# A change to a kernel

A Trainium2 kernel in Tile for eight cores. Each change is traced through the code before it is run; then its result is given, and at the end why.

## The inputs

From the reference program:

~~~python
kernel_name = 'mk_audio_tower_d1_tok_audfeat768_r4_2f3e78'
~~~

The reference program's inputs, by name, type and shape, before any split over the cores:

~~~text
x: bfloat16 [4, 750, 192]
L0_tok_gamma: bfloat16 [192]
L0_tok_beta: bfloat16 [192]
L0_tok_w: bfloat16 [192]
L0_tok_b: bfloat16 [1]
L0_attn_Wq: bfloat16 [192, 192]
L0_attn_Wk: bfloat16 [192, 192]
L0_attn_Wv: bfloat16 [192, 192]
L0_attn_Wproj: bfloat16 [192, 192]
L0_ffn_Wg: bfloat16 [192, 8]
L0_ffn_W1: bfloat16 [8, 192, 768]
L0_ffn_b1: bfloat16 [8, 768]
L0_ffn_W2: bfloat16 [8, 768, 192]
L0_ffn_b2: bfloat16 [8, 192]
~~~

## The kernel

This version passes the check below.

~~~python
import contextlib
import numpy as np
import ml_dtypes
import concourse.bass as bass
import concourse.tile as tile
from concourse import mybir
F32 = mybir.dt.float32
BF = mybir.dt.bfloat16
F16 = mybir.dt.float16
U32 = mybir.dt.uint32
OP = mybir.AluOpType
ACTF = mybir.ActivationFunctionType
NB, N, D, KEEP = 4, 750, 192, 525
PT, NCH = 125, 6
NH, HD = 12, 16
C = 528
Q = 264
E, DF, NM = 8, 768, 6
DG = D + 16
class Half:
    def __init__(self, name, j0, n, T, chunks):
        self.name, self.j0, self.n, self.T, self.TP, self.chunks = name, j0, n, T, n // T, chunks
HA = Half("A", 0, 128, 1, (0, 1))
HB = Half("B", 128, 136, 2, (2, 3, 4))
def input_shard_spec():
    return {"x": (("core_a", "core_b"), None, None)}
def _consts():
    bf = ml_dtypes.bfloat16
    fold = np.zeros((128, 128), np.float32)
    for k in range(128):
        for m in range(128):
            if k // 32 == m // 32 and k % 16 == m % 16:
                fold[k, m] = 1
    i2 = np.concatenate([np.eye(64), np.eye(64)], 0).astype(np.float32)
    perm = np.zeros((192, 384), np.float32)
    for h in range(NH):
        base = (h // 4) * 128 + (h % 4) * 32
        for d in range(HD):
            perm[h * 16 + d, base + d] = 1
            if d % 2 == 0:
                perm[h * 16 + d + 1, base + 16 + d] = -1
            else:
                perm[h * 16 + d - 1, base + 16 + d] = 1
    permk = np.zeros((128, 768), np.float32)
    permk[:96, :384] = perm[:96]
    permk[:96, 384:] = perm[96:]
    sel = np.zeros((128, 1024), np.float32)
    for e in range(8):
        sel[e, 128 * e:128 * e + 128] = 1
    io8 = np.tile(np.arange(8, dtype=np.float32)[None], (128, 1))
    cb = np.concatenate([permk, fold, i2, sel, io8], 1).astype(bf)
    tab = np.zeros((8, 128, 592), np.float16)
    cs = np.zeros((8, 128, C), np.float32)
    freq = 1.0 / 10000.0 ** (np.arange(8, dtype=np.float32) / 8)
    for pid in range(8):
        h = pid % 2
        pos = np.arange(C) ^ h
        tab[pid, :, :C] = pos
        tab[pid, :, C:] = pos[:128, None] <= (2 * np.arange(64) + h)[None, :]
        ang = pos[None, :].astype(np.float32) * freq[:, None].astype(np.float32)
        for s in range(4):
            for d in range(16):
                cs[pid, 32 * s + d] = np.cos(ang[d // 2])
                cs[pid, 32 * s + 16 + d] = np.sin(ang[d // 2])
    return cb, tab, cs
def weave(*plan):
    for gen, k in plan:
        i = 0
        while k is None or i < k:
            if next(gen, "end") == "end":
                break
            i += 1
def run(gen):
    for _ in gen:
        pass
def kernel(tc, ins, outs):
    nc = tc.nc
    out = outs[0]
    cb_np, tab_np, cs_np = _consts()
    d_cb = nc.inline_tensor(cb_np, name="cst_bf")
    d_tab = nc.inline_tensor(tab_np, name="cst_tab")
    d_cs = nc.inline_tensor(cs_np, name="cst_cs")
    MM = nc.tensor.matmul
    st = contextlib.ExitStack()
    with st:
        con = st.enter_context(tc.sbuf_pool(name="con", bufs=1))
        wk = st.enter_context(tc.sbuf_pool(name="wk", bufs=1))
        ps = st.enter_context(tc.psum_pool(name="ps", bufs=1))
        def sbank(p, name):
            return ps.tile([p, 512], F32, name=name, tag="s", bufs=4)
        def bank(p, name, tag):
            return ps.tile([p, 512], F32, name=name, tag=tag, bufs=1)
        everyA = con.tile([HA.TP, 8, D], BF, name="everyA")
        everyB = con.tile([HB.TP, 2, 8, D], BF, name="everyB")
        xg = con.tile([PT, NCH, DG], BF, name="xg")
        x = xg[:, :, 0:D]
        xsrc = ins["x"][0].rearrange("(c p) d -> p c d", p=PT)
        nc.sync.dma_start(out=x[:, 0:3, :], in_=xsrc[:, 0:3, :])
        nc.scalar.dma_start(out=x[:, 3:6, :], in_=xsrc[:, 3:6, :])
        gcol = con.tile([96, 2, 2], BF, name="gcol")
        nc.sync.dma_start(out=gcol[:, 0, :], in_=ins["L0_tok_gamma"][:].rearrange("(k p) -> p k", p=96))
        nc.sync.dma_start(out=gcol[:, 1, :], in_=ins["L0_tok_w"][:].rearrange("(k p) -> p k", p=96))
        wgn = con.tile([96, 2, 8], BF, name="wgn")
        nc.sync.dma_start(out=wgn[:], in_=ins["L0_ffn_Wg"][:, :].rearrange("(k p) e -> p k e", p=96))
        pid = nc.sync.partition_id()
        cb = con.tile([128, cb_np.shape[1]], BF, name="cb")
        wqkv = {}
        for nm in ("Wk", "Wq", "Wv", "Wproj"):
            wqkv[nm] = con.tile([96, 2, D], BF, name=nm)
        def wload(nm):
            nc.sync.dma_start(out=wqkv[nm][:], in_=ins["L0_attn_" + nm][:, :].rearrange("(k p) d -> p k d", p=96))
        wload("Wk")
        nc.sync.dma_start(out=cb[:], in_=d_cb[:, :])
        tab = con.tile([128, 592], F16, name="tab")
        nc.sync.dma_start(out=tab[:], in_=d_tab[bass.ds(pid, 1), :, :].rearrange("a p f -> (a p) f"))
        wload("Wq")
        wload("Wv")
        cs = con.tile([128, C], F32, name="cs")
        nc.sync.dma_start(out=cs[:], in_=d_cs[bass.ds(pid, 1), :, :].rearrange("a p f -> (a p) f"))
        wload("Wproj")
        b2s = con.tile([8, D], BF, name="b2s")
        nc.sync.dma_start(out=b2s[:], in_=ins["L0_ffn_b2"][:, :])
        w1a = con.tile([128, E, DF], BF, name="w1a")
        w1b = con.tile([65, E, DF], BF, name="w1b")
        w2 = con.tile([128, E, NM, D], BF, name="w2")
        nc.sync.dma_start(out=w1b[64:65, :, :], in_=ins["L0_ffn_b1"][:, :].unsqueeze(0))
        for g in range(4):
            es = slice(2 * g, 2 * g + 2)
            nc.sync.dma_start(out=w1a[:, es, :], in_=ins["L0_ffn_W1"][es, 0:128, :].rearrange("e p f -> p e f"))
            nc.sync.dma_start(out=w1b[0:64, es, :], in_=ins["L0_ffn_W1"][es, 128:192, :].rearrange("e p f -> p e f"))
            for e in (2 * g, 2 * g + 1):
                nc.sync.dma_start(out=w2[:, e, :, :], in_=ins["L0_ffn_W2"][e].rearrange("(m p) d -> p m d", p=128))
        perm = cb[:96, 0:768].rearrange("p (k f) -> p k f", k=2)
        fold = cb[:, 768:896]
        i2 = cb[:, 896:960]
        sel = cb[0:8, 960:1984]
        iota8 = cb[:, 1984:1992]
        iota = tab[:PT, 0:C]
        mask = tab[:, C:C + 64]
        ident = con.tile([128, 128], BF, name="ident")
        nc.gpsimd.memset(ident[:], 0.0)
        nc.gpsimd.affine_select(out=ident[:], in_=ident[:], pattern=[[1, 128]], compare_op=OP.not_equal,
                                fill=1.0, base=0, channel_multiplier=-1)
        warm = con.tile([1, 8], F32, name="warm")
        nc.vector.memset(warm[:], 0.0)
        nc.scalar.activation(out=warm[:], in_=warm[:], func=ACTF.Erf)
        dummy = con.tile([128, 512], BF, name="dummy")
        nc.vector.memset(dummy[:], 0.0)
        onesb = con.tile([128, 128], BF, name="onesb")
        nc.vector.memset(onesb[:], 1.0)
        mones = con.tile([PT, 1], BF, name="mones")
        nc.vector.memset(mones[:], -1.0)
        mhalf = con.tile([128, NCH], F32, name="mhalf")
        nc.vector.memset(mhalf[:], -0.5)
        identf = con.tile([PT, PT], F32, name="identf")
        nc.gpsimd.tensor_copy(out=identf[:], in_=ident[:PT, :PT])
        rbase = con.tile([PT, NCH], F32, name="rbase")
        nc.gpsimd.iota(rbase[:], pattern=[[PT, NCH]], base=0, channel_multiplier=1, allow_small_or_imprecise_dtypes=True)
        vx = con.tile([128, 5, NH, 32], BF, name="vx")
        xn2s = {}
        for H in (HA, HB):
            xn2s[H] = con.tile([H.TP, H.T, 256], BF, name="xn2" + H.name)
        front = tc.manual_schedule(engines={mybir.EngineType.PE, mybir.EngineType.Activation, mybir.EngineType.DVE, mybir.EngineType.Pool})
        front.__enter__()
        pw = bank(128, "pwarm", "z")
        def busy(k):
            for _ in range(k):
                MM(pw[:], lhsT=dummy[:, 0:128], rhs=dummy[:], start=True, stop=True)
        busy(5)
        def heat(p, k, w=512):
            for _ in range(k):
                MM(p[:, 0:w], lhsT=dummy[:, 0:p.shape[0]], rhs=dummy[:, 0:w], start=True, stop=True)
        xt = con.tile([96, 2, N], BF, name="xt")
        gw32 = wk.tile([96, 2], F32, name="gw32")
        gwr = wk.tile([96, 2, 2], BF, name="gwr")
        bst = wk.tile([PT, NCH, 6], F32, name="bst")
        mv = wk.tile([PT, NCH, 2], F32, name="mv")
        for hf in range(2):
            p = [sbank(96, "pxt") for _ in range(2)]
            for c in range(3):
                for io in range(2):
                    MM(p[io][:, PT * c:PT * c + PT], lhsT=x[:, 3 * hf + c, 96 * io:96 * io + 96], rhs=ident[:PT, :PT], start=True, stop=True)
            for io in range(2):
                nc.scalar.copy(out=xt[:, io, 375 * hf:375 * hf + 375], in_=p[io][:, 0:375])
            for c in range(3):
                nc.vector.bn_stats(out=bst[:, 3 * hf + c, :], in_=x[:, 3 * hf + c, :])
            if hf == 0:
                nc.vector.tensor_tensor(out=gw32[:], in0=gcol[:, 0, :], in1=gcol[:, 1, :], op=OP.mult)
                nc.vector.tensor_copy(out=gwr[:, :, 0], in_=gw32[:])
                nc.vector.tensor_tensor(out=gwr[:, :, 1], in0=gw32[:], in1=gwr[:, :, 0], op=OP.subtract)
            busy(2)
        for c in range(NCH):
            nc.vector.bn_aggr(out=mv[:, c, :], in_=bst[:, c, :])
        pd = bank(PT, "pd", "m")
        for c in [NCH] + list(range(NCH)):
            for io in range(2):
                l = xt[:, io, PT * c:PT * c + PT] if c < NCH else onesb[:96, 0:PT]
                MM(pd[:, 2 * c:2 * c + 2], lhsT=l, rhs=gwr[:, io, :], start=(io == 0), stop=(io == 1))
        busy(4)
        ve = wk.tile([PT, NCH], F32, name="ve")
        nc.vector.tensor_scalar(out=ve[:], in0=mv[:, :, 1], scalar1=1e-5, scalar2=None, op0=OP.add)
        rv = wk.tile([PT, NCH], F32, name="rv")
        nc.vector.reciprocal(out=rv[:], in_=ve[:])
        dcp = wk.tile([PT, NCH + 1, 2], F32, name="dcp")
        nc.vector.tensor_copy(out=dcp[:].rearrange("p a b -> p (a b)"), in_=pd[:, 0:14])
        ds = wk.tile([PT, NCH + 1], F32, name="ds")
        nc.vector.tensor_tensor(out=ds[:], in0=dcp[:, :, 0], in1=dcp[:, :, 1], op=OP.add)
        nd = wk.tile([PT, NCH], F32, name="nd")
        nc.vector.scalar_tensor_tensor(out=nd[:], in0=mv[:, :, 0], scalar=ds[:, NCH:NCH + 1], in1=ds[:, 0:NCH], op0=OP.mult, op1=OP.subtract)
        dr = wk.tile([PT, NCH], F32, name="dr")
        nc.vector.scalar_tensor_tensor(out=dr[:], in0=nd[:], scalar=-1.0, in1=rv[:], op0=OP.mult, op1=OP.mult)
        ab = wk.tile([PT, NCH], F32, name="ab")
        nc.vector.scalar_tensor_tensor(out=ab[:], in0=nd[:], scalar=-1.0, in1=nd[:], op0=OP.mult, op1=OP.max)
        key = wk.tile([PT, NCH], F32, name="key")
        nc.vector.tensor_tensor(out=key[:], in0=ab[:], in1=dr[:], op=OP.mult)
        nkey = wk.tile([PT, NCH], F32, name="nkey")
        nc.vector.tensor_scalar(out=nkey[:], in0=key[:], scalar1=-1.0, scalar2=None, op0=OP.mult)
        def split(dst, src):
            nc.vector.tensor_copy(out=dst[:, :, 0:8], in_=src)
            nc.vector.tensor_tensor(out=dst[:, :, 8:16], in0=src, in1=dst[:, :, 0:8], op=OP.subtract)
        pg = bank(96, "pg", "Y")
        for k in range(2):
            MM(pg[:, 0:8], lhsT=onesb[:96, 0:96], rhs=wgn[:, k, :], start=(k == 0), stop=(k == 1))
        wgc = wk.tile([96, 2, 8], F32, name="wgc")
        nc.vector.scalar_tensor_tensor(out=wgc[:], in0=pg[:, 0:8].unsqueeze(1).to_broadcast([96, 2, 8]), scalar=-1.0 / D, in1=wgn[:], op0=OP.mult, op1=OP.add)
        wgh = wk.tile([96, 2, 16], BF, name="wgh")
        split(wgh, wgc[:])
        wpt = con.tile([96, 2, DG], BF, name="wpt")
        rstd = wk.tile([PT, NCH], F32, name="rstd")
        nc.gpsimd.tensor_tensor(out=rstd[:], in0=ve[:], in1=mhalf[:PT, :], op=OP.pow)
        nmr = wk.tile([PT, NCH], F32, name="nmr")
        nc.gpsimd.tensor_tensor(out=nmr[:], in0=mv[:, :, 0], in1=rstd[:], op=OP.mult)
        nc.gpsimd.tensor_scalar(out=nmr[:], in0=nmr[:], scalar1=-1.0, scalar2=None, op0=OP.mult)
        nc.gpsimd.memset(vx[:], 1.0)
        kps = [sbank(PT, "kps") for _ in range(2)]
        kv = [k[:].rearrange("p (c b) -> p c b", b=128)[:, :, 0:PT] for k in kps]
        for c in reversed(range(NCH)):
            MM(kv[c // 4][:, c % 4, :], lhsT=key[:, c:c + 1].to_broadcast([PT, PT]), rhs=identf[:], start=True, stop=True)
        sbc = wk.tile([PT, NCH, PT], F32, name="sbc")
        xn = con.tile([PT, NCH, D], BF, name="xn")
        def norm(c):
            nc.scalar.activation(out=xn[:, c, :], in_=x[:, c, :], func=ACTF.Identity, bias=nmr[:, c:c + 1], scale=rstd[:, c:c + 1])
        norm(0)
        nc.scalar.copy(out=sbc[:, 4:6, :], in_=kv[1][:, 0:2, :])
        norm(1)
        nc.scalar.copy(out=sbc[:, 0:4, :], in_=kv[0])
        G = wk.tile([PT, NCH, NCH, PT], BF, name="G")
        U = wk.tile([PT, NCH, PT], BF, name="U")
        acc = wk.tile([PT, NCH], F32, name="acc")
        for c in reversed(range(NCH)):
            nc.vector.tensor_scalar(out=G[:, c, c:NCH, :], in0=sbc[:, c:NCH, :], scalar1=key[:, c:c + 1], scalar2=0.0,
                                    op0=OP.is_gt, op1=OP.add, accum_out=acc[:, c:c + 1])
        for lo in (3, 0):
            for c in range(lo, lo + 3):
                nc.scalar.activation(out=U[:, c, :], in_=sbc[:, c, :], func=ACTF.Sign, bias=nkey[:, c:c + 1])
            nc.scalar.activation(out=U[:, lo:lo + 3, :], in_=U[:, lo:lo + 3, :], func=ACTF.Square)
            nc.gpsimd.affine_select(out=U[:, lo:lo + 3, :], in_=U[:, lo:lo + 3, :], pattern=[[0, 3], [1, PT]], compare_op=OP.is_gt, fill=0.0, base=0, channel_multiplier=-1)
        for c in range(2, NCH):
            norm(c)
        for H in (HA, HB):
            nc.gpsimd.memset(xn2s[H][:, :, 192:193], 1.0)
            nc.gpsimd.memset(xn2s[H][:, :, 193:256], 0.0)
        def stack_w(nm):
            w = wqkv[nm]
            p = [sbank(96, "pw") for _ in range(2)]
            o = con.tile([96, 2, 384], BF, name="st" + nm)
            for io in range(2):
                for k in range(2):
                    MM(p[io][:, 0:384], lhsT=w[:, k, 96 * io:96 * io + 96], rhs=perm[:, k, :], start=(k == 0), stop=(k == 1))
                nc.scalar.copy(out=o[:, io, :], in_=p[io][:, 0:384])
            return o
        def transpose_w(nm, o, tag):
            p = bank(96, "pt" + nm, tag)
            for io in range(2):
                for k in range(2):
                    MM(p[:, 192 * io + 96 * k:192 * io + 96 * k + 96], lhsT=wqkv[nm][:, k, 96 * io:96 * io + 96], rhs=ident[:96, :96], start=True, stop=True)
            nc.scalar.copy(out=o, in_=p[:, 0:384].rearrange("p (a b) -> p a b", a=2))
        wks = stack_w("Wk")
        wqs = stack_w("Wq")
        wvt = con.tile([96, 2, D], BF, name="wvt")
        transpose_w("Wv", wvt[:], "h")
        transpose_w("Wproj", wpt[:, :, 0:D], "Y")
        pr = bank(PT, "pr", "m")
        for k in range(2):
            for ko in range(2):
                MM(pr[:96, 32 + 16 * k:48 + 16 * k], lhsT=wqkv["Wproj"][:, ko, 96 * k:96 * k + 96], rhs=wgh[:, ko, :], start=(ko == 0), stop=(ko == 1))
        for c in range(NCH):
            for io in range(2):
                MM(pr[:, 128 + 16 * c:144 + 16 * c], lhsT=xt[:, io, PT * c:PT * c + PT], rhs=wgh[:, io, :], start=(io == 0), stop=(io == 1))
        first = True
        for c in reversed(range(NCH)):
            for c2 in range(c + 1, NCH):
                MM(pr[:, c2:c2 + 1], lhsT=G[:, c, c2, :], rhs=mones[:], start=first, stop=False, skip_group_check=True)
                first = False
            if c == 1:
                busy(1)
                for cc_ in (3, 4, 5, 0, 1, 2):
                    MM(pr[:, cc_:cc_ + 1], lhsT=U[:, cc_, :], rhs=mones[:], start=False, stop=False, skip_group_check=True)
            elif c:
                busy(1 if c > 3 else 2 if c == 2 else 1)
        busy(2)
        rb = wk.tile([PT, NCH], F32, name="rb")
        nc.vector.tensor_tensor(out=rb[:], in0=acc[:], in1=rbase[:], op=OP.add)
        rank = wk.tile([PT, NCH], F32, name="rank")
        nc.vector.tensor_tensor(out=rank[:], in0=pr[:, 0:NCH], in1=rb[:], op=OP.add)
        P = con.tile([PT, NCH, C], BF, name="P")
        for lo, hi in ((0, 256), (256, C)):
            for c in range(NCH):
                nc.vector.tensor_scalar(out=P[:, c, lo:hi], in0=iota[:, lo:hi], scalar1=rank[:, c:c + 1], scalar2=None, op0=OP.is_equal)
        front.__exit__(None, None, None)
        xnt = con.tile([96, 2, C], BF, name="xnt")
        kt = con.tile([128, 3, C], BF, name="kt")
        qt = con.tile([128, 3, Q], BF, name="qt")
        def permute(H):
            c0, nc_ = 2 * H.j0, 2 * H.n
            if H is HA:
                p = [sbank(96, "px") for _ in range(2)]
                for c in range(NCH):
                    for io in range(2):
                        MM(p[io][:, 0:nc_], lhsT=xn[:, c, 96 * io:96 * io + 96], rhs=P[:, c, c0:c0 + nc_], start=(c == 0), stop=(c == NCH - 1))
                nc.scalar.copy(out=xnt[:, 0, c0:c0 + nc_], in_=p[0][:, 0:nc_])
                nc.scalar.copy(out=xnt[:, 1, c0:c0 + nc_], in_=p[1][:, 0:nc_])
                heat(bank(128, "heat", "z"), 2)
                return
            p = [bank(96, "px", "m"), bank(96, "px", "h")]
            for io in range(2):
                for c in range(NCH):
                    MM(p[io][:, 0:nc_], lhsT=xn[:, c, 96 * io:96 * io + 96], rhs=P[:, c, c0:c0 + nc_], start=(c == 0), stop=(c == NCH - 1))
                    if c == 2:
                        yield
                nc.scalar.copy(out=xnt[:, io, c0:c0 + nc_], in_=p[io][:, 0:nc_])
                yield
        def qkv(H):
            c0, nc_, n = 2 * H.j0, 2 * H.n, H.n
            p = sbank(128, "pqa")
            for j in range(3):
                for io in range(2):
                    MM(p[:, n * j:n * j + n], lhsT=wqs[:, io, 128 * j:128 * j + 128], rhs=xnt[:, io, c0:c0 + nc_:2], start=(io == 0), stop=(io == 1))
            qa = wk.tile([128, 3, n], BF, name="qa", tag="qa", bufs=2)
            nc.vector.tensor_tensor(out=qa[:], in0=p[:, 0:3 * n].rearrange("p (a b) -> p a b", a=3),
                                    in1=cs[:, c0:c0 + nc_:2].unsqueeze(1).to_broadcast([128, 3, n]), op=OP.mult)
            yield
            for j in range(3):
                p = sbank(128, "pk")
                for io in range(2):
                    MM(p[:, 0:nc_], lhsT=wks[:, io, 128 * j:128 * j + 128], rhs=xnt[:, io, c0:c0 + nc_], start=(io == 0), stop=(io == 1))
                nc.vector.tensor_tensor(out=kt[:, j, c0:c0 + nc_], in0=p[:, 0:nc_], in1=cs[:, c0:c0 + nc_], op=OP.mult)
            yield
            pf = bank(128, "pq", "z")
            MM(pf[:, 0:3 * n], lhsT=fold, rhs=qa[:].rearrange("p a b -> p (a b)"), start=True, stop=True)
            nc.scalar.copy(out=qt[:, :, H.j0:H.j0 + n], in_=pf[:, 0:3 * n].rearrange("p (a b) -> p a b", a=3))
            yield
            pv = bank(128, "pvv", "z")
            for i, c in enumerate(H.chunks[:2]):
                for io in range(2):
                    MM(pv[:, D * i:D * i + D], lhsT=xnt[:, io, 128 * c:128 * c + 128], rhs=wvt[:, io, :], start=(io == 0), stop=(io == 1))
            for i, c in enumerate(H.chunks[:2]):
                nc.scalar.copy(out=vx[:, c, :, 0:16], in_=pv[:, D * i:D * i + D].rearrange("p (h d) -> p h d", h=NH))
            if len(H.chunks) > 2:
                pv = bank(128, "pv4", "z")
                for io in range(2):
                    MM(pv[0:16, 0:D], lhsT=xnt[:, io, 512:528], rhs=wvt[:, io, :], start=(io == 0), stop=(io == 1))
                nc.scalar.copy(out=vx[0:16, 4, :, 0:16], in_=pv[0:16, 0:D].rearrange("p (h d) -> p h d", h=NH))
            yield
        def router_terms():
            wpg = wk.tile([96, 2, 8], F32, name="wpg")
            nc.vector.reduce_sum(out=wpg[:], in_=pr[:96, 32:64].rearrange("p (k s e) -> p k e s", k=2, s=2), axis=mybir.AxisListType.X)
            split(wpt[:, :, D:DG], wpg[:])
            xwg = wk.tile([PT, NCH, 8], F32, name="xwg")
            nc.vector.reduce_sum(out=xwg[:], in_=pr[:, 128:224].rearrange("p (k s e) -> p k e s", k=NCH, s=2), axis=mybir.AxisListType.X)
            split(xg[:, :, D:DG], xwg[:])
        def attention(H, S):
            n = H.n
            last = H.chunks[-1]
            todo = [(c, sp) for c in range(last + 1) for sp in range(2)]
            def geo(c):
                q0 = max(H.j0, 64 * c)
                return q0, H.j0 + n - q0, (128 if c < 4 else 16)
            def weights(c, sp):
                q0, m, nk = geo(c)
                p = [sbank(128, "psc") for _ in range(2)]
                for j in range(3):
                    for s in range(2):
                        r = 32 * (2 * sp + s)
                        MM(p[s][:nk, j * m:j * m + m], lhsT=kt[r:r + 32, j, 128 * c:128 * c + nk], rhs=qt[r:r + 32, j, q0:q0 + m], start=True, stop=True)
                ws = []
                dg = min(64, m) if 64 * c >= H.j0 else 0
                for s in range(2):
                    w32 = wk.tile([128, 3, m], F32, name="w32", tag="w32", bufs=4)
                    nc.scalar.activation(out=w32[:nk].rearrange("p a b -> p (a b)"), in_=p[s][:nk, 0:3 * m], func=ACTF.Erf, scale=0.25)
                    w = wk.tile([128, 3, m], BF, name="w", tag="w", bufs=8)
                    if dg:
                        nc.vector.scalar_tensor_tensor(out=w[:nk, :, 0:dg], in0=w32[:nk, :, 0:dg], scalar=1.0,
                                                       in1=mask[:nk, 0:dg].unsqueeze(1).to_broadcast([nk, 3, dg]), op0=OP.add, op1=OP.mult)
                    if m > dg:
                        nc.vector.tensor_scalar(out=w[:nk, :, dg:m], in0=w32[:nk, :, dg:m], scalar1=1.0, scalar2=None, op0=OP.add)
                    ws.append(w)
                return ws
            def av(c, sp, ws):
                if "Y" not in S:
                    S["Y"] = bank(128, "Y", "Y")
                Y = S["Y"]
                q0, m, nk = geo(c)
                for j in range(3):
                    for s in range(2):
                        sl = 2 * sp + s
                        MM(Y[32 * sl:32 * sl + 32, j * n + q0 - H.j0:j * n + n], lhsT=vx[:nk, c, 4 * j + sl, :], rhs=ws[s][:nk, j, :],
                           start=(c == 0 and j == 0), stop=(c == last), tile_position=(0, 32 * sl), skip_group_check=True)
            held = []
            def score():
                if todo:
                    held.append((*todo[0], weights(*todo[0])))
                    todo.pop(0)
            def mix():
                if held:
                    av(*held.pop(0))
            return score, mix
        def chain_begin(H, S):
            T, TP = H.T, H.TP
            h = bank(TP, "hps", "h")
            S["h"] = h
            for t in range(T):
                for c in range(NCH):
                    a = 2 * (H.j0 + t)
                    MM(h[:, DG * t:DG * t + DG], lhsT=P[:, c, a:a + 2 * T * (TP - 1) + 1:2 * T], rhs=xg[:, c, :],
                       start=(t == 0 and c == 0), stop=False, skip_group_check=True)
        def chain(H, S, heats):
            T, TP, n, nm = H.T, H.TP, H.n, H.name
            Y = S["Y"]
            ysb = wk.tile([128, 3, n], BF, name="ysb" + nm)
            nc.scalar.copy(out=ysb[:].rearrange("p a b -> p (a b)"), in_=Y[:, 0:3 * n])
            yield
            pt = [bank(TP, "pty", "m" if t == 0 else "Y") for t in range(T)]
            heat(pt[0], heats[0])
            for t in range(T):
                for j in range(3):
                    MM(pt[t][:, 128 * j:128 * j + 128], lhsT=ysb[:, j, t::T], rhs=ident[:], start=True, stop=True)
            den = wk.tile([TP, T, NH], F32, name="den" + nm)
            pv = [pt[t][:, 0:384].rearrange("p (h x) -> p h x", x=32) for t in range(T)]
            for t in range(T):
                nc.vector.tensor_scalar(out=den[:, t, :], in0=pv[t][:, :, 16], scalar1=1e-6, scalar2=None, op0=OP.max)
            rec = wk.tile([TP, T, NH], F32, name="rec" + nm)
            nc.vector.reciprocal(out=rec[:], in_=den[:])
            yn = wk.tile([TP, T, D], BF, name="yn" + nm)
            for t in range(T):
                nc.vector.tensor_tensor(out=yn[:, t, :].rearrange("p (h d) -> p h d", h=NH), in0=pv[t][:, :, 0:16],
                                        in1=rec[:, t, :].unsqueeze(2).to_broadcast([TP, NH, 16]), op=OP.mult)
            yield
            p = bank(96, "pyt", "m")
            heat(p, heats[1])
            for k in range(2):
                for t in range(T):
                    o = n * k + TP * t
                    MM(p[:, o:o + TP], lhsT=yn[:, t, 96 * k:96 * k + 96], rhs=ident[:TP, :TP], start=True, stop=True)
            yt = wk.tile([96, 2, n], BF, name="yt" + nm)
            nc.scalar.copy(out=yt[:].rearrange("p a b -> p (a b)"), in_=p[:, 0:2 * n])
            yield
            h = S["h"]
            for t in range(T):
                for k in range(2):
                    MM(h[:, DG * t:DG * t + DG], lhsT=yt[:, k, TP * t:TP * t + TP], rhs=wpt[:, k, :], start=False, stop=(k == 1), skip_group_check=True)
            bs = wk.tile([TP, T, 6], F32, name="bs" + nm)
            mv2 = wk.tile([TP, T, 2], F32, name="mv2" + nm)
            for t in range(T):
                nc.vector.bn_stats(out=bs[:, t, :], in_=h[:, DG * t:DG * t + D])
            for t in range(T):
                nc.vector.bn_aggr(out=mv2[:, t, :], in_=bs[:, t, :])
            ve2 = wk.tile([TP, T], F32, name="ve2" + nm)
            nc.vector.tensor_scalar(out=ve2[:], in0=mv2[:, :, 1], scalar1=1e-5, scalar2=None, op0=OP.add)
            rs2 = wk.tile([TP, T], F32, name="rs2" + nm)
            nc.gpsimd.tensor_tensor(out=rs2[:], in0=ve2[:], in1=mhalf[:TP, 0:T], op=OP.pow)
            hv = h[:, 0:DG * T].rearrange("p (t c) -> p t c", t=T)
            lg = wk.tile([TP, T, 8], F32, name="lg" + nm)
            nc.vector.reduce_sum(out=lg[:], in_=hv[:, :, D:DG].rearrange("p t (s e) -> p t e s", s=2), axis=mybir.AxisListType.X)
            m8 = wk.tile([TP, T, 8], F32, name="m8" + nm)
            ix = wk.tile([TP, T, 8], U32, name="ix" + nm)
            for t in range(T):
                nc.vector.max(out=m8[:, t, :], in_=lg[:, t, :])
            for t in range(T):
                nc.vector.max_index(out=ix[:, t, :], in_max=m8[:, t, :], in_values=lg[:, t, :])
            df = wk.tile([TP, T], F32, name="df" + nm)
            nc.vector.tensor_tensor(out=df[:], in0=m8[:, :, 0], in1=m8[:, :, 1], op=OP.subtract)
            ixf = wk.tile([TP, T, 2], F32, name="ixf" + nm)
            nc.vector.tensor_copy(out=ixf[:], in_=ix[:, :, 0:2])
            dz = wk.tile([TP, T], F32, name="dz" + nm)
            nc.vector.tensor_tensor(out=dz[:], in0=df[:], in1=rs2[:], op=OP.mult)
            sg = wk.tile([TP, 2, T], F32, name="sg" + nm)
            nc.scalar.activation(out=sg[:, 0, :], in_=dz[:], func=ACTF.Sigmoid)
            nc.scalar.activation(out=sg[:, 1, :], in_=dz[:], func=ACTF.Sigmoid, scale=-1.0)
            xn2 = xn2s[H]
            for t in range(T):
                nc.vector.tensor_scalar(out=xn2[:, t, 0:192], in0=h[:, DG * t:DG * t + D], scalar1=mv2[:, t, 0:1], scalar2=rs2[:, t:t + 1], op0=OP.subtract, op1=OP.mult)
            cwa = wk.tile([TP, 2, T, 8], F32, name="cwa" + nm)
            cw = wk.tile([TP, T, 8], BF, name="cw" + nm)
            for t in range(T):
                for i in range(2):
                    nc.vector.tensor_scalar(out=cwa[:, i, t, :], in0=iota8[:TP, :], scalar1=ixf[:, t, i:i + 1], scalar2=sg[:, i, t:t + 1], op0=OP.is_equal, op1=OP.mult)
            nc.vector.tensor_tensor(out=cw[:], in0=cwa[:, 0], in1=cwa[:, 1], op=OP.add)
            hsb = con.tile([TP, T, D], F32, name="hsb" + nm)
            S["hsb"] = hsb
            nc.scalar.copy(out=hsb[:], in_=hv[:, :, 0:D])
            yield
            p = bank(128, "pa", "m")
            heat(p, heats[2])
            for i in range(2):
                for t in range(T):
                    o = n * i + TP * t
                    MM(p[:, o:o + TP], lhsT=xn2[:, t, 128 * i:128 * i + 128], rhs=ident[:TP, :TP], start=True, stop=True)
            xab = con.tile([128, 2, n], BF, name="xab" + nm)
            S["xab"] = xab
            nc.scalar.copy(out=xab[:].rearrange("p a b -> p (a b)"), in_=p[:, 0:2 * n])
            yield
            p = bank(8, "pct", "m")
            heat(p, heats[3])
            for t in range(T):
                MM(p[:, TP * t:TP * t + TP], lhsT=cw[:, t, :], rhs=ident[:TP, :TP], start=True, stop=True)
            cwt = con.tile([8, n], BF, name="cwt" + nm)
            S["cwt"] = cwt
            nc.vector.tensor_copy(out=cwt[:], in_=p[:, 0:n])
            yield
            cbc = con.tile([128, E, n], BF, name="cbc" + nm)
            xe = con.tile([128, E, 2, n], BF, name="xe" + nm)
            S["xe"] = xe
            def weigh(e):
                eng = nc.vector if e % 2 == 0 else nc.gpsimd
                eng.tensor_tensor(out=xe[:, e], in0=xab[:], in1=cbc[:, e, :].unsqueeze(1).to_broadcast([128, 2, n]), op=OP.mult)
            for e0 in (0, 3, 6):
                es = range(e0, min(e0 + 3, E))
                p = bank(128, "pcb", "m")
                for e in es:
                    MM(p[:, n * (e - e0):n * (e - e0 + 1)], lhsT=sel[:, 128 * e:128 * e + 128], rhs=cwt[:], start=True, stop=True)
                nc.scalar.copy(out=cbc[:, e0:e0 + len(es), :].rearrange("p a b -> p (a b)"), in_=p[:, 0:n * len(es)])
                for e in es:
                    weigh(e)
                yield
        def moe(H, S):
            T, TP, n, nm = H.T, H.TP, H.n, H.name
            xe, cwt, hsb = (S[k] for k in ("xe", "cwt", "hsb"))
            z = bank(128, "z", "z")
            hT = {}
            def up(e):
                p = [sbank(128, "hp") for _ in range(2)]
                h = wk.tile([128, NM, n], BF, name="hT", tag="hT", bufs=3)
                for m in range(NM):
                    for k in range(2):
                        for c in range(2):
                            w = (w1a if k == 0 else w1b)[:, e, 128 * m + 64 * c:128 * m + 64 * c + 64]
                            r = xe[:, e, 0, :] if k == 0 else xe[0:65, e, 1, :]
                            MM(p[m // 3][64 * c:64 * c + 64, n * (m % 3):n * (m % 3) + n], lhsT=w, rhs=r, start=(m % 3 == 0 and k == 0), stop=(k == 1),
                               tile_position=(0, 64 * c), skip_group_check=True)
                nc.scalar.activation(out=h[:, 0:3, :].rearrange("p a b -> p (a b)"), in_=p[0][:, 0:3 * n], func=ACTF.Relu)
                nc.vector.tensor_scalar(out=h[:, 3:6, :].rearrange("p a b -> p (a b)"), in0=p[1][:, 0:3 * n], scalar1=0.0, scalar2=None, op0=OP.max)
                hT[e] = h
            def down(e):
                h = hT[e]
                for g in range(0, NM, 2):
                    for m, d in ((g, 0), (g, 1), (g + 1, 0), (g + 1, 1), (g, 2), (g + 1, 2)):
                        o = 64 * (d if d < 2 else m % 2)
                        zz = z[o:o + 64, 0:n] if d < 2 else z[o:o + 64, n:2 * n]
                        MM(zz, lhsT=w2[:, e, m, 64 * d:64 * d + 64], rhs=h[:, m, :], start=(e == 0 and m == 0 and d < 2), stop=False,
                           tile_position=(0, o), skip_group_check=True)
            up(0)
            yield
            for e in range(1, E):
                up(e)
                yield
                down(e - 1)
                yield
            down(E - 1)
            for d in range(3):
                o = 64 * (d % 2)
                zz = z[o:o + 64, 0:n] if d < 2 else z[o:o + 64, n:2 * n]
                MM(zz, lhsT=b2s[:, 64 * d:64 * d + 64], rhs=cwt[:], start=False, stop=True, tile_position=(0, o), skip_group_check=True)
            yield
            zs = wk.tile([128, 2, n], BF, name="zs" + nm)
            nc.scalar.copy(out=zs[:, 0, :], in_=z[:, 0:n])
            nc.vector.tensor_copy(out=zs[:, 1, :], in_=z[:, n:2 * n])
            fin = con.tile([TP, T, D], BF, name="fin" + nm)
            p = bank(TP, "pf", "m")
            for t in range(T):
                MM(p[:, D * t:D * t + 128], lhsT=zs[:, 0, TP * t:TP * t + TP], rhs=ident[:], start=True, stop=True)
                MM(p[:, D * t + 128:D * t + 192], lhsT=zs[:, 1, TP * t:TP * t + TP], rhs=i2, start=True, stop=True)
            nc.vector.tensor_tensor(out=fin[:].rearrange("p a b -> p (a b)"), in0=p[:, 0:D * T], in1=hsb[:].rearrange("p a b -> p (a b)"), op=OP.add)
            S["fin"] = fin
            yield
        with tc.collective(replica_groups=[list(range(8))], shared_outs=[everyA[:], everyB[:]], sems=2) as cc:
            SA, SB = {}, {}
            middle = tc.manual_schedule(engines={mybir.EngineType.PE})
            middle.__enter__()
            run(permute(HA))
            pB, qA, qB = permute(HB), qkv(HA), qkv(HB)
            def go(*gens):
                for g in gens:
                    if callable(g):
                        g()
                    else:
                        next(g, None)
            PA, VA = attention(HA, SA)
            PB, VB = attention(HB, SB)
            cA, cB = chain(HA, SA, (0, 0, 0, 0)), chain(HB, SB, (0, 0, 0, 0))
            mA = moe(HA, SA)
            go(qA, qA, pB, pB, qA, pB, pB, PA, qA, qB, PA, qB, VA, PA, qB, VA, PA, qB, VA, VA)
            go(cA)
            router_terms()
            hz = bank(128, "heatz", "z")
            def hot(k):
                return lambda: heat(hz, k)
            chain_begin(HA, SA)
            go(PB, cA, PB, hot(2), cA, VB, cA, PB, VB, hot(2), PB, VB, hot(1), cA, lambda: chain_begin(HB, SB), cA, hot(1), PB, VB, cA, hot(2), PB, VB, cA, hot(3))
            go(PB, VB, cA, hot(2), mA, PB, VB, mA, PB, VB, mA, VB, mA, VB, cB, mA)
            for _ in range(12):
                go(mA, cB)
            run(cB)
            run(mA)
            inc = cc.remote_dma_broadcast_einops(everyA[:], SA["fin"][:, 0, :], remote_sem=cc.sems[0], repeat="R p f -> S p R f")
            mb = moe(HB, SB)
            for _ in range(6):
                next(mb)
            cc.wait_inc(cc.sems[0], inc, acquire=[everyA[:]])
            nc.sync.dma_start(out=out[:, 0:256, :].rearrange("b (p h) d -> p b (h d)", h=2), in_=everyA[:].rearrange("p (b h) d -> p b (h d)", h=2))
            run(mb)
            inc = 0
            for t in range(2):
                inc += cc.remote_dma_broadcast_einops(everyB[:, t], SB["fin"][:, t, :], remote_sem=cc.sems[1], repeat="R p f -> S p R f")
            middle.__exit__(None, None, None)
            cc.wait_inc(cc.sems[1], inc, acquire=[everyB[:]])
        for t in range(2):
            eng = nc.sync if t == 0 else nc.scalar
            eng.dma_start(out=out[:, 256:524, :].rearrange("b (p t h) d -> t p b (h d)", t=2, h=2)[t], in_=everyB[0:67, t].rearrange("p (b h) d -> p b (h d)", h=2))
        nc.sync.dma_start(out=out[:, 524, :].unsqueeze(0), in_=everyB[67:68, 0, 0:8:2, :])
~~~

## The check

Each version is built for the chip and then run in the instruction-level simulator with its race detector on. The run must end, and the outputs must be finite and agree with the reference within bounds. A version can fail by a data race, a semaphore race, a deadlock, NaN or inf, wrong values, a read of memory that it has not written, or a refusal by the build. The simulator fills memory that was never written with NaN and refuses most reads of bytes that still belong to an earlier tile. Tile gives a tile its slot at its first write; tiles of one tag take their slots in the order in which the code first writes them, while other ready work may be reordered; a deadlock over slots is found when the kernel is built.

## Change 1, to the kernel above

~~~diff
--- before.py
+++ after.py
@@ -350,14 +350,14 @@
             MM(pf[:, 0:3 * n], lhsT=fold, rhs=qa[:].rearrange("p a b -> p (a b)"), start=True, stop=True)
             nc.scalar.copy(out=qt[:, :, H.j0:H.j0 + n], in_=pf[:, 0:3 * n].rearrange("p (a b) -> p a b", a=3))
             yield
-            pv = bank(128, "pvv", "z")
+            pv = bank(128, "pvv", "Y" if H is HA else "m")
             for i, c in enumerate(H.chunks[:2]):
                 for io in range(2):
                     MM(pv[:, D * i:D * i + D], lhsT=xnt[:, io, 128 * c:128 * c + 128], rhs=wvt[:, io, :], start=(io == 0), stop=(io == 1))
             for i, c in enumerate(H.chunks[:2]):
                 nc.scalar.copy(out=vx[:, c, :, 0:16], in_=pv[:, D * i:D * i + D].rearrange("p (h d) -> p h d", h=NH))
             if len(H.chunks) > 2:
-                pv = bank(128, "pv4", "z")
+                pv = bank(128, "pv4", "h")
                 for io in range(2):
                     MM(pv[0:16, 0:D], lhsT=xnt[:, io, 512:528], rhs=wvt[:, io, :], start=(io == 0), stop=(io == 1))
                 nc.scalar.copy(out=vx[0:16, 4, :, 0:16], in_=pv[0:16, 0:D].rearrange("p (h d) -> p h d", h=NH))
@@ -396,24 +396,25 @@
                         nc.vector.tensor_scalar(out=w[:nk, :, dg:m], in0=w32[:nk, :, dg:m], scalar1=1.0, scalar2=None, op0=OP.add)
                     ws.append(w)
                 return ws
-            def av(c, sp, ws):
+            def av(c, ws):
                 if "Y" not in S:
                     S["Y"] = bank(128, "Y", "Y")
                 Y = S["Y"]
                 q0, m, nk = geo(c)
                 for j in range(3):
-                    for s in range(2):
-                        sl = 2 * sp + s
-                        MM(Y[32 * sl:32 * sl + 32, j * n + q0 - H.j0:j * n + n], lhsT=vx[:nk, c, 4 * j + sl, :], rhs=ws[s][:nk, j, :],
+                    for sl in range(4):
+                        MM(Y[32 * sl:32 * sl + 32, j * n + q0 - H.j0:j * n + n], lhsT=vx[:nk, c, 4 * j + sl, :], rhs=ws[sl][:nk, j, :],
                            start=(c == 0 and j == 0), stop=(c == last), tile_position=(0, 32 * sl), skip_group_check=True)
             held = []
             def score():
                 if todo:
-                    held.append((*todo[0], weights(*todo[0])))
-                    todo.pop(0)
+                    c, sp = todo.pop(0)
+                    held.append(weights(c, sp))
+            done = []
             def mix():
-                if held:
-                    av(*held.pop(0))
+                if len(held) >= 2:
+                    av(len(done), held.pop(0) + held.pop(0))
+                    done.append(1)
             return score, mix
         def chain_begin(H, S):
             T, TP = H.T, H.TP
@@ -599,17 +600,16 @@
             PB, VB = attention(HB, SB)
             cA, cB = chain(HA, SA, (0, 0, 0, 0)), chain(HB, SB, (0, 0, 0, 0))
             mA = moe(HA, SA)
-            go(qA, qA, pB, pB, qA, pB, pB, PA, qA, qB, PA, qB, VA, PA, qB, VA, PA, qB, VA, VA)
+            go(qA, qA, pB, pB, qA, pB, pB, PA, qA, qB, PA, qB, VA, PA, PA, qB, VA)
             go(cA)
             router_terms()
             hz = bank(128, "heatz", "z")
             def hot(k):
                 return lambda: heat(hz, k)
             chain_begin(HA, SA)
-            go(PB, cA, PB, hot(2), cA, VB, cA, PB, VB, hot(2), PB, VB, hot(1), cA, lambda: chain_begin(HB, SB), cA, hot(1), PB, VB, cA, hot(2), PB, VB, cA, hot(3))
-            go(PB, VB, cA, hot(2), mA, PB, VB, mA, PB, VB, mA, VB, mA, VB, cB, mA)
-            for _ in range(12):
-                go(mA, cB)
+            go(qB, cA, PB, PB, cA, hot(1), cA, PB, VB, PB, hot(2), cA, cA, PB, VB, cA, PB, hot(1), cA, VB, PB, hot(2), mA)
+            go(cA, mA, PB, mA, VB, PB, mA, PB, mA, VB, mA, VB)
+            go(cB, mA, lambda: chain_begin(HB, SB), cB, mA, mA, cB, mA, cB, mA, mA, mA, cB, mA, cB, mA, cB, mA, cB)
             run(cB)
             run(mA)
             inc = cc.remote_dma_broadcast_einops(everyA[:], SA["fin"][:, 0, :], remote_sem=cc.sems[0], repeat="R p f -> S p R f")
~~~

### Trace

1. The diff by hunk.
   - `qkv` hunk: `pvv` moves from PSUM tag "z" to "Y" for HA and "m" for HB. `pv4` (HB only) moves from "z" to "h". Each of these tags has `bufs=1`.
   - `av`/`score`/`mix` hunk: `av` now takes four weight tiles (both `sp` halves of one chunk) and loops `sl` over 0..3. `mix` acts only when two entries are held. The tags involved are "s" (4 slots), "w" (8), "w32" (4) and "Y".
   - Schedule hunk: new interleaving of `qA`, `qB`, `PA`, `VA`, `PB`, `VB`, `cA`, `cB`, `mA`, `hot` and `chain_begin`. This sets the order of instructions and of first writes on "m", "h", "Y", "z" and "s".

2. `qkv` step count. There are four `yield`s: after `qa`, after the `kt` loop, after `qt`, and after the `pvv`/`pv4` block. So the V projection runs on the fourth `next`. For HA the first `go` holds `qA, qA, ..., qA, ..., qA`, which is four, so HA's V block runs there. For HB the same line holds `qB` three times (`qA, qB, PA, qB, VA, PA, PA, qB, VA`). HB's V block is therefore left to the `qB` that opens `go(qB, cA, PB, ...)`.

3. HA `pvv` on "Y". Earlier users are `pg` (read by `wgc`) and `ptWproj` (read by the copy into `wpt`), both emitted in the front part. Next comes `pvv`, read by the two copies into `vx`, then `S["Y"]` at the first `VA`. The matmuls on `pvv` all precede the first `av` in code order. The ScalarE copies depend on nothing later on PE than the matmuls on `pvv`, so the slot comes free. This closes.

4. `av` operands. `weights(c, 0)` returns s=0,1 with rows `r = 32*(2*sp+s)` = 0,32, and `weights(c, 1)` gives 64,96. The concatenated list is indexed by `sl` 0..3, and `vx[:nk, c, 4*j + sl, :]` matches. `todo` runs (0,0),(0,1),(1,0),..., so each pair popped from the front belongs to chunk `len(done)`. `start=(c == 0 and j == 0)` still fires once per 32-partition quadrant, since each `sl` writes its own quadrant. By the Trainium skill's PSUM page the clear is per bank and written quadrant, so later columns find their bits clear and overwrite, and quadrants do not disturb each other. The weights agree.

5. `PA`/`VA` counts: `PA` four times and `VA` twice, the first after two scores and the second after four. HA's chunks 0 and 1 are both mixed before `go(cA)` copies `Y`. No chunk is lost.

6. `PB`/`VB` counts. HB has 5 chunks × 2 = 10 scores. The second `go` has 7 `PB` and 3 `VB`; the third has 3 `PB` and 3 `VB`. Held counts run 3→1, 3→1, 2→0, 2→0, 2→0, so five `av` calls occur and the sixth `VB` does nothing. At most three entries (6 `w` tiles) are held, against 8 slots. `cB` starts after all of them.

7. HB `pvv` on "m". `pr` and `px` come earlier. `router_terms` reads `pr` on VectorE, an engine not listed in `middle`, so those reads need not wait behind the later PE work. `px` is drained by the copy into `xnt`. `pvv` precedes `pty` in code. Nothing later on PE reaches into those earlier "m" tiles, so this change alone closes.

8. HB `pv4` on "h". The question is who owns "h" at that moment. The lines run in this order:
   - `go(cA)`: only the `ysb` step.
   - `router_terms()`.
   - `chain_begin(HA, SA)`: `h = bank(TP, "hps", "h")`, with six matmuls for `t = 0` into `h`, all `stop=False`. This takes the single "h" slot.
   - `go(qB, ...)`: the fourth step of HB, where `len(H.chunks) > 2` holds since `chunks` is (2, 3, 4). It runs `pv = bank(128, "pv4", "h")` and `MM(pv[0:16, 0:D], ...)`.
   So `pv4` asks for the slot after `hps` of HA has it.

9. When `hps` of HA is released. Its later accessors are in the fourth `cA` step: `MM(h[:, DG * t:DG * t + DG], lhsT=yt[:, k, ...], rhs=wpt[:, k, :], ...)`, then `bn_stats`, the `lg` reduction, `xn2` and the `hsb` copy. `cA` step 1 is `go(cA)`. Steps 2, 3 and 4 are the first three `cA` in the second `go`, all after `qB`. The release of a tile depends on all its accessors, so it waits for a PE matmul that comes later in code.

10. Could the PE run those `wpt` matmuls before `pv4`? The section is inside `middle = tc.manual_schedule(engines={mybir.EngineType.PE})`, which names PE as an engine scheduled by hand, so its instructions stand in code order. The Trainium skill's TensorE page also has matmuls starting and finishing in program order, with only weight loads pulled ahead. The cycle is:
   - the first `pv4` matmul waits for the "h" slot;
   - the slot waits for `hps` of HA to be released;
   - the release waits for the `yt`×`wpt` matmul into `hps`;
   - that matmul stands behind `pv4` on PE.
   With `bufs=1` there is no second slot. Could first-write order rescue it by giving "h" to `pv4` first? No: the `hps` matmuls are written earlier in code and the tag follows that order.

11. In the version before, all four `qB` steps ran before `chain_begin(HA, SA)` and `pv4` sat on "z". The first write to `hz`, also on "z", came only with the later `hot(2)`. The cycle is thus new, made by the tag "h" together with moving the last `qB` past `chain_begin`.

12. Remaining places. `cA` reaches its ninth step with the `cA` that opens the third `go`. The first `mA` runs after the eighth, when `xe` for experts 0..5 exists. Experts 6 and 7 are written by the ninth, before `up(6)`. The last `hot` precedes the first `mA`, so `hz` is finished before `z` is written. `chain_begin(HB, SB)` comes after HA's `hsb` copy and before `cB`'s fourth step. No further fault appears there.

13. Weighing. The attention rewrite and its counts agree; the one fault is `pv4` waiting on "h". It does not depend on timing, because the PE order and the tag order are both fixed by the code. The forecast is a deadlock over slots, found when the kernel is built.

Verdict before the run: it deadlocks (chance of passing: 4 in 100).

### Result

The version deadlocked.

~~~text
concourse.bass_interp.DeadlockException: Deadlock detected!
Tile pv4_630 (needed by I-631, InstMatmult from kernel.py::362) is waiting for a slot of tag 'h' of pool 'ps' (bufs=1); all of that tag's slots are held by hps_616.
If the tiles on a line above must be live at the same time, raise bufs= for their tag or give some of them another tag.
Core 0, ins I-632, InstMatmult from kernel.py::362 deadlocked waiting for instruction I-631, InstMatmult from kernel.py::362 to start in instruction I-632
Core 0, ins I-633, InstTensorCopy from kernel.py::363 deadlocked waiting for instruction I-632, InstMatmult from kernel.py::362 to complete in instruction I-633
Core 0, ins I-635, InstMatmult from kernel.py::438 deadlocked waiting for instruction I-632, InstMatmult from kernel.py::362 to start in instruction I-635
Core 0, ins I-636, InstMatmult from kernel.py::438 deadlocked waiting for instruction I-635, InstMatmult from kernel.py::438 to start in instruction I-636
Core 0, ins I-637, InstMatmult from kernel.py::438 deadlocked waiting for instruction I-636, InstMatmult from kernel.py::438 to start in instruction I-637
Core 0, ins I-639, InstTensorScalarPtr from kernel.py::442 deadlocked waiting for instruction I-637, InstMatmult from kernel.py::438 to complete in instruction I-639
Core 0, ins I-639, InstTensorScalarPtr from kernel.py::442 deadlocked waiting for instruction I-636, InstMatmult from kernel.py::438 to complete in instruction I-639
Core 0, ins I-641, InstReciprocal from kernel.py::444 deadlocked waiting for instruction I-639, InstTensorScalarPtr 
~~~

## Trying a fix

Steps 8 to 10 found it. `pv4_630`, needed by I-631 at line 362, waits for the one slot of tag 'h', held by `hps_616`. The matmuls at line 438 are queued on PE behind I-632, as step 10 has it. `pv4` needs a tag whose previous owner finishes earlier in PE order.

~~~diff
--- before.py
+++ after.py
@@ -358,5 +358,5 @@
                 nc.scalar.copy(out=vx[:, c, :, 0:16], in_=pv[:, D * i:D * i + D].rearrange("p (h d) -> p h d", h=NH))
             if len(H.chunks) > 2:
-                pv = bank(128, "pv4", "h")
+                pv = bank(128, "pv4", "m")
                 for io in range(2):
                     MM(pv[0:16, 0:D], lhsT=xnt[:, io, 512:528], rhs=wvt[:, io, :], start=(io == 0), stop=(io == 1))
~~~

On "m" the previous owner is HB's `pvv`, whose matmuls and two copies into `vx` all precede `pv4` in code; the next owner is HA's `pty`, written after it. Tag "h" then passes from `px` to HA's `hps` and on to HB's, after the `hsb` copy. No tile or bank is added. Ten `PB` and five effective `VB` still match. The remaining risk is a second fault in the new interleaving that the deadlock hid; a recount of its steps shows none. Chance of passing: 92 in 100.

The patched version passed the check.

The run confirms that `pv4` on "m" builds and passes; the patched version was not run on a chip. The patch cures the fault for the check and keeps the change's schedule and attention rewrite. In the patch `pv4`'s first matmul waits for the two copies out of HB's `pvv`, as it did in the kernel before the change, where both tiles were on "z". The line 438 matmuls in the message are `pty`'s, in the second `cA` step. The `yt`×`wpt` matmuls of step 10 come two `cA` steps later, and the printed part of the message does not reach them; their place behind `pv4` is read from the code. Putting `pv4` back on "z" is another place to mend, untested here: `hz` is first written later.

## Why change 1 failed

With one slot, a tile's first write waits for every accessor of the tile that holds the slot. The engine in `manual_schedule` keeps code order, so no such accessor may stand behind that write on PE, nor wait for an instruction that does. Here the `yt`×`wpt` matmuls into HA's `hps` stand behind `pv4`'s first matmul. The slot rule is Tile's; the order comes from the code. Before the change `pv4` used "z", and all four `qB` steps ran before `chain_begin(HA, SA)`.

On a chip. The build stops while the instructions are being ordered, so no program exists and nothing reaches a chip.

The trace in hindsight. The forecast of a deadlock was right. Steps 8 to 10 decided it, and the message confirms the tile, the tag and the holder.

The counts of steps 2, 5, 6 and 12 hold when recounted from the code: three `qB` in the first `go`, five `av` calls for HB, and the ninth `cA` step opening the third `go`.

The patched version leaves `pvv` on "m", the attention rewrite and the new schedule as the change wrote them, and it passed. That bears out steps 3, 4 and 7 in the simulator, though no run tested those hunks alone.

To carry over. When a change moves a tile to another single-slot PSUM tag and also moves its code in a hand-ordered PE schedule, list the tile that holds that tag at the new place. Check that no accessor of that holder stands later on PE than the new tile's first write, and that none on another engine waits for a PE instruction that does.
